# Two-layer batched graph network with degree normalization and softmax-weighted residual output

A Trainium2 kernel in Tile, and a series of changes to it. Each change is traced through the code, then its result is given.

The kernel takes 32 batch elements through two graph layers, with row normalization, degree-scaled adjacency, masking, and a softmax whose weights scale values added to the residual. Most matrix products work on operands held as seven block slots, built by `left_sums` and `right_sums`. `run` steps a product generator and, after each step, executes the calls that a `Plan` registered for that step, in list order. Most transposed operands are made by writing rows to DRAM scratch, reading them back into tiles of tag `"s"`, and applying `nc.vector.transpose`. `tc.manual_schedule(engines=engines)` lists all five engines, so their order is the traced one, while the framework derives waits and slot releases from recorded tile accesses.

## The inputs

The reference program's inputs, by name, type and shape:

~~~text
x: float32 [32, 512, 512]
adj: float32 [32, 512, 512]
nodemask: float32 [32, 512]
L0_gnn_W: float32 [512, 1024]
L1_gnn_Wqk: float32 [512, 1024]
L1_gnn_Wv: float32 [512, 512]
~~~

## The kernel

This version passes the check below. Parts that the changes do not touch are left out, as marked.

~~~python
import math
from contextlib import ExitStack
import concourse.bass as bass
import concourse.tile as tile
from concourse import mybir
from concourse.bass import ts
from concourse.masks import make_identity
from concourse._compat import with_exitstack
from concourse.bass_isa import ReduceOp
F32 = mybir.dt.float32
AF = mybir.ActivationFunctionType
ALU = mybir.AluOpType
AX = mybir.AxisListType
P = 128
DEG_EPS = 1e-6
LN_EPS = 1e-5
@with_exitstack
def kernel_body(
    ctx: ExitStack,
    tc: tile.TileContext,
    x: bass.AP,
    adj: bass.AP,
# ... lines 23 to 27 left out
):
    nc = tc.nc
    B, N, F = x.shape
    C = N // P
    H = F // 2
    Q = 4
    R = 32
    assert N == F == 512 and w0.shape[0] == F and wv.shape[1] == F and B > 3
    scale = 1.0 / math.sqrt(wqk.shape[1] // 2)
    const = ctx.enter_context(tc.tile_pool(name="const", bufs=1))
    big = ctx.enter_context(tc.tile_pool(name="big", bufs=1))
    small = ctx.enter_context(tc.tile_pool(name="small", bufs=2))
    dram = ctx.enter_context(tc.tile_pool(name="dram", bufs=2, space=bass.MemoryType.DRAM))
    ps_m = ctx.enter_context(tc.tile_pool(name="ps_m", bufs=6, space=bass.MemoryType.PSUM))
    ps_r = ctx.enter_context(tc.tile_pool(name="ps_r", bufs=2, space=bass.MemoryType.PSUM))
    LEFT = {1: 0, 2: 1, 3: 2, 4: 3, 5: 4, 6: 5, 7: 6}
    RIGHT = {1: 0, 2: 2, 3: 3, 4: 1, 5: 4, 6: 5, 7: 6}
    LEFT_IN = {1: 0, 2: 2, 3: 1, 4: 3, 5: 4, 6: 5, 7: 6}
    PLACE = {2: 0, 3: 1, 4: 2, 7: 3, 1: 4, 6: 5, 5: 6}
    AT = {p: j for j, p in PLACE.items()}
    ORDER = [1, 2, 6, 5, 7, 3, 4]
    def slots(tag, bufs, name, pool=None):
        return (pool or big).tile([P, 7, 2, H], F32, tag=tag, bufs=bufs, name=name)
    def block(name):
        return big.tile([P, 2, H], F32, tag="tmp", bufs=4, name=name)
    def mm_tile(name):
        return ps_m.tile([P, 2, H], F32, tag="m", name=name)
    def seed_tile(name):
        return ps_r.tile([P, 2, H], F32, tag="r", name=name)
    def add(o, a, b, on=None):
        (on or nc.vector).tensor_tensor(o, a, b, op=ALU.add)
    def sub(o, a, b, on=None):
        (on or nc.vector).tensor_tensor(o, a, b, op=ALU.subtract)
    def copy(o, i):
        nc.scalar.activation(o, i, AF.Copy)
    def left_sums(s, on=None):
        return [
            lambda: add(s(4), s(2), s(3), on), lambda: sub(s(6), s(0), s(2), on),
            lambda: sub(s(5), s(4), s(0), on), lambda: sub(s(2), s(1), s(5), on),
        ]
    def right_sums(s, on=None):
        return [
            lambda: sub(s(4), s(1), s(0), on), lambda: sub(s(6), s(3), s(1), on),
            lambda: sub(s(5), s(3), s(4), on), lambda: sub(s(1), s(2), s(5), on),
        ]
    def of(t):
        return lambda i: t[:, i]
# ... lines 75 to 87 left out
        def m(k, p, first):
            for n, (lt, rt) in enumerate(terms):
                block_product(k, p, lt, rt, first and n == 0)
                yield
# ... lines 92 to 129 left out
    def right(t):
        return lambda k: t[:, RIGHT[k]]
    def run(phase, n, plan):
        for i in range(n):
            if phase is not None:
                next(phase)
            for f in plan.get(i, []):
                f()
        if phase is not None:
            assert next(phase, "end") == "end"
    class Later:
        def __init__(self, tiles, c):
            self.tiles, self.c = tiles, c
        def __getitem__(self, k):
            return self.tiles[self.c][k]
    class Plan(dict):
        def at(self, n, f, *args):
            self.setdefault(n, []).append(lambda: f(*args))
    def by_rows(src):
        t = src.rearrange("(q c r) f -> q r c f", q=Q, c=C)
        return [t[q] for q in range(Q)]
    def load_rows(t, src):
        for q, rows in enumerate(by_rows(src)):
            nc.sync.dma_start(out=t[q * R:(q + 1) * R, :, :], in_=rows)
    def half_tile(name):
        return big.tile([P, 2, 512], F32, tag="n", bufs=2, name=name)
    one_queue, two_queues = (nc.sync, nc.sync), (nc.sync, nc.scalar)
    def half_rows(t, src, h, queues=one_queue):
        for q, rows in enumerate(by_rows(src)):
            queues[q % 2].dma_start(out=t[q * R:(q + 1) * R, :, :], in_=rows[:, 2 * h:2 * h + 2, :])
    def exchange(src, name, t=None, queues=one_queue):
        if t is None:
            t = big.tile([P, 8, P], F32, tag="s", bufs=2, name=name)
        for q in range(Q):
            queues[q % 2].dma_start(
                out=t[q * R:(q + 1) * R, :, :], in_=src[:, :, ts(q, P)].rearrange("k r j -> r k j")
            )
        return t
    mhalf = const.tile([P, C], F32, name="mhalf")
    nc.vector.memset(mhalf, -0.5)
    X, AT_, DEG, W, Y, H1M, H1T, U, TV, HT = ({} for _ in range(10))
    def xu_tile(name):
        return big.tile([P, C * 512], F32, tag="xu", bufs=2, name=name)
    def room_x(b):
        t = xu_tile(f"xu_{b}")
        X[b] = t.rearrange("p (c f) -> p c f", c=C)
        U[b] = t.rearrange("p (k i f) -> p k i f", k=4, i=2)
    def load_x(b):
        room_x(b)
        load_rows(X[b], x[b])
    def norm_tiles(name):
        k = name[0]
        mv = small.tile([P, C, 2], F32, tag=f"mv{k}", name=f"mv{name}")
        rstd = small.tile([P, C], F32, tag=f"rstd{k}", name=f"rstd{name}")
        nmr = small.tile([P, C], F32, tag=f"nmr{k}", name=f"nmr{name}")
        return mv, rstd, nmr
    def statistics(src, t, c, name):
        st = small.tile([P, 6], F32, tag="st", bufs=4, name=f"st{name}_{c}")
        nc.vector.bn_stats(st, src)
        nc.vector.bn_aggr(t[0][:, c, :], st)
    def variance(t, a=0, b=C):
        mv, rstd, nmr = t
        nc.vector.tensor_scalar(rstd[:, a:b], mv[:, a:b, 1], LN_EPS, None, op0=ALU.add)
        nc.gpsimd.tensor_tensor(rstd[:, a:b], rstd[:, a:b], mhalf[:, a:b], op=ALU.pow)
    def shift(t, a=0, b=C):
        mv, rstd, nmr = t
        nc.vector.scalar_tensor_tensor(
            nmr[:, a:b], mv[:, a:b, 0], -1.0, rstd[:, a:b], op0=ALU.mult, op1=ALU.mult
        )
    def normalize(o, i, t, c):
        nc.scalar.activation(o, i, AF.Relu, scale=t[1][:, c:c + 1], bias=t[2][:, c:c + 1])
    def scratch(tag, name):
        return dram.tile([C, P, 512], F32, tag=tag, name=name)
    def halves(d):
        return d.rearrange("(h c) (q r) j -> h (c q) r j", h=2, q=Q)
    class Turned:
        def __init__(self, tag, b):
            self.d = scratch(f"d{tag}", f"d{tag}_{b}")
            self.tag, self.b = tag, b
            self.s = {}
        def read(self, h):
            self.s[h] = exchange(halves(self.d)[h], f"s{self.tag}_{self.b}_{h}")
        def turn(self, h, dst):
            o = dst[:, 2 * h:2 * h + 2, :, :].rearrange("p a b (k r) -> p k (a b) r", r=R)
            nc.vector.transpose(o, self.s.pop(h).rearrange("p k (c r) -> p k c r", r=R))
        def turn_slot(self, h, a, slot):
            o = slot.rearrange("p (b k r) -> p k b r", b=2, r=R)
            nc.vector.transpose(o, self.s[h][:, :, ts(a, 2 * R)].rearrange("p k (c r) -> p k c r", r=R))
    class FrontH:
        def __init__(self, b):
            self.b = b
            self.to = Turned("hT", b)
            self.t = norm_tiles(f"0_{b}")
            self.n = {}
        def load(self, h, t=None):
            self.n[h] = half_tile(f"n_{self.b}_{h}") if t is None else t
            half_rows(self.n[h], x[self.b], h)
        def stats(self, c):
            statistics(self.n[c // 2][:, c % 2, :], self.t, c, f"0_{self.b}")
        def write(self, c):
            v = self.n[c // 2][:, c % 2, :]
            normalize(v, v, self.t, c)
            nc.sync.dma_start(out=self.to.d[c], in_=v)
        def turn(self, h):
            self.to.turn(h, HT.get(self.b, hT))
        def sums(self, i):
            left_sums(of(HT.get(self.b, hT)))[i]()
    class FrontA:
        def __init__(self, b):
            self.b = b
            self.to = Turned("aT", b)
            DEG[b] = small.tile([P, C], F32, tag="deg", bufs=4, name=f"deg_{b}")
            self.rdeg = small.tile([P, C], F32, tag="rdeg", name=f"rdeg_{b}")
            self.n = {}
        def load(self, h):
            self.n[h] = half_tile(f"a_{self.b}_{h}")
            half_rows(self.n[h], adj[self.b], h)
        def sum(self, c):
            v = self.n[c // 2][:, c % 2, :]
            nc.scalar.activation(v, v, AF.Copy, accum_out=DEG[self.b][:, c:c + 1])
        def degrees(self, h):
            v = DEG[self.b][:, 2 * h:2 * h + 2]
            nc.vector.tensor_scalar(v, v, DEG_EPS, None, op0=ALU.max)
            nc.vector.reciprocal(self.rdeg[:, 2 * h:2 * h + 2], v)
        def factor(self):
            W[self.b] = small.tile([P, C], F32, tag="wd", bufs=3, name=f"wd_{self.b}")
            nc.gpsimd.tensor_tensor(W[self.b], DEG[self.b], mraw[:, :, self.b], op=ALU.mult)
        def write(self, c):
            v = self.n[c // 2][:, c % 2, :]
            nc.scalar.activation(v, v, AF.Copy, scale=self.rdeg[:, c:c + 1])
            nc.sync.dma_start(out=self.to.d[c], in_=v)
        def turn(self, h):
            if h == 0 and self.b not in AT_:
                AT_[self.b] = slots("aT", 1, f"aT_{self.b}")
            self.to.turn(h, AT_[self.b])
        def sums(self, i):
            left_sums(of(AT_[self.b]))[i]()
    class FrontH1:
        def __init__(self, b):
            self.b = b
            self.to = Turned("h1T", b)
            self.t = norm_tiles(f"1_{b}")
            self.x1 = dram.tile([P, 2048], F32, tag="dx1", name=f"dx1_{b}")
            self.raw = {}
        def stats(self, c):
            statistics(X[self.b][:, c, :], self.t, c, f"1_{self.b}")
        def keep(self):
            nc.sync.dma_start(out=self.x1, in_=X[self.b].rearrange("p c f -> p (c f)"))
        def rows(self, c):
            return H1M[self.b][:, 2 * (c // 2):2 * (c // 2) + 2, c % 2, :]
        def write(self, c, t=None):
            if c == 0:
                H1M[self.b] = slots("yh", 1, f"h1m_{self.b}")
            self.raw[c] = self.rows(c) if t is None else t
            normalize(self.raw[c], X[self.b][:, c, :].rearrange("p (a f) -> p a f", a=2), self.t, c)
            nc.sync.dma_start(out=self.to.d[c].rearrange("p (a f) -> p a f", a=2), in_=self.raw[c])
        def mask(self, c):
            nc.scalar.activation(self.rows(c), self.raw[c], AF.Copy, scale=mraw[:, c, self.b:self.b + 1])
        def masked_sums(self, i):
            right_sums(of(H1M[self.b]))[i]()
        def turn(self, h):
            if h == 0:
                H1T[self.b] = big.tile([P, 7, 7, P], F32, tag="h1T", bufs=1, name=f"h1T_{self.b}")
            for a in range(2):
                self.to.turn_slot(h, a, H1T[self.b][:, 2 * h + a, 0:4, :].rearrange("p i f -> p (i f)"))
        def sums(self, i):
            left_sums(lambda s: H1T[self.b][:, s, 0:4, :])[i]()
        def inner_sums(self, i):
            swap = {0: 0, 1: 2, 2: 1, 3: 3, 4: 4, 5: 5, 6: 6}
            left_sums(lambda n: H1T[self.b][:, :, swap[n], :])[i]()
    class Stream:
        def __init__(self):
            self.d = dram.tile([7, P, 2, H], F32, tag="dw1", bufs=1, name="dw1")
            self.tiles = []
            self.n = 0
        def load(self):
            k = ORDER[self.n % 7]
            t = big.tile([P, 2, H], F32, tag="w1", bufs=4, name=f"w1_{self.n}")
            nc.sync.dma_start(out=t, in_=self.d[RIGHT[k]])
            self.tiles.append((k, t))
            self.n += 1
        def take(self, k):
            want, t = self.tiles.pop(0)
            assert want == k
            return t
    def into(t):
        def finish(r, c, o, p, s):
            if s is None:
                copy(t[:, 2 * r + c, :, :], p)
            else:
                add(o, p, s)
        return (lambda r, c: t[:, 2 * r + c, :, :]), finish
    def layer0_y(b):
        if b not in Y:
            Y[b] = slots("yh", 1, f"y_{b}")
        return product(f"y_{b}", [(HT.get(b, hT), right(w2R))], *into(Y[b]), sooner=b < 2)
    def layer0_out(b, w1):
        def place(r, c):
            return block(f"o_{b}_{r}{c}")
        def finish(r, c, o, p, s):
            dst = X[b][:, 2 * r:2 * r + 2, ts(c, H)]
            if s is not None:
                add(o, p, s)
                p = o
            nc.vector.scalar_tensor_tensor(dst, p, 0.0, dst, op0=ALU.max, op1=ALU.add)
        return product(f"o_{b}", [(HT.get(b, hT), w1), (AT_[b], right(Y[b]))], place, finish)
    def layer1_u(b):
        return product(f"u_{b}", [(AT_[b], right(H1M[b]))], *into(U[b]), seed=b + 1 == B)
    def layer1_tv(b):
# ... lines 339 to 356 left out
        def part(o, n):
            first = [0, 4, 8, 10][n] + (2 if n < 2 else 3) * (o % 2)
            return t[:, o // 2, :, first:first + min(2, 7 - 2 * n), :].rearrange("p w b f -> p w (b f)")
        def parts(k, banks, first, use):
            for half in m(k, banks, first):
                yield
                for n in half:
                    use(n, banks[n][:, :, 0:P * min(2, 7 - 2 * n)])
        def keep(o):
            return lambda n, p: copy(part(o, n), p)
        def plus(o):
            return lambda n, p: add(part(o, n), p, part(o, n))
        pp, pr, pq, m5 = {}, {}, {}, {}
        def keep5(n, p):
            m5[n] = block(f"m5_tv_{b}_{n}")[:, :, 0:P * min(2, 7 - 2 * n)]
            copy(m5[n], p)
# ... lines 373 to 375 left out
        yield from parts(5, pq, True, keep5)
        yield from parts(7, pp, False, lambda n, p: add(part(3, n), p, m5[n]))
        yield from parts(3, pq, False, plus(1))
        yield from parts(4, pp, False, keep(2))
    def layer1_one(b, which):
# ... lines 381 to 397 left out
        def part(o, n):
            rows = t[:, o // 2, which]
            if n == 0:
                return rows[:, 0:8, :].rearrange("p (n c i) f -> p n c i f", n=2, c=2)[:, :, o % 2]
            return rows[:, 8 + 3 * (o % 2):11 + 3 * (o % 2), :]
        def like(n, p):
            if n == 0:
                return p.rearrange("p (n i f) -> p n i f", n=2, i=2)
            return p[:, 0:3 * P].rearrange("p (i f) -> p i f", f=P)
        def parts(k, banks, first, use):
            for n in m(k, banks, first):
                yield
                use(n, like(n, banks[n]))
        def keep(o):
            return lambda n, p: copy(part(o, n), p)
        def plus(o):
            return lambda n, p: add(part(o, n), p, part(o, n))
        pp, pr, pq, m5 = {}, {}, {}, {}
        def keep5(n, p):
            m5[n] = like(n, block(f"m5_w_{which}_{b}_{n}").rearrange("p a f -> p (a f)"))
            copy(m5[n], p)
# ... lines 419 to 421 left out
        yield from parts(5, pq, True, keep5)
        yield from parts(7, pp, False, lambda n, p: add(part(3, n), p, m5[n]))
        yield from parts(3, pq, False, plus(1))
        yield from parts(4, pp, False, keep(2))
    def whole(b, which):
        lt = H1T[b][:, :, 0:4, :].rearrange("p s (d r) f -> p s d (r f)", d=2)
        def rt(k):
            return mvR[:, RIGHT[k], 0:4, which, :].rearrange("p (d e) f -> p d e f", d=2)
        return lt, rt
    def layer1_t(b):
        t = TV[b] = tv
        def rows(r, c):
            return t[:, r, 0, 0:8, :].rearrange("p (a i) f -> p a i f", a=2)[:, :, 2 * c:2 * c + 2, :]
        def finish(r, c, o, p, s):
            p = p.rearrange("p a (i f) -> p a i f", i=2)
            if s is None:
                copy(rows(r, c), p)
            else:
                add(rows(r, c), p, s.rearrange("p a (i f) -> p a i f", i=2))
        return product(f"t_{b}", [whole(b, 0)], lambda r, c: rows(r, c).rearrange("p a i f -> p a (i f)"), finish, seed=True)
    def layer1_v(b, post):
        lt, rt = whole(b, 1)
# ... lines 444 to 475 left out
    class Post:
        def __init__(self, b, f1):
            self.b, self.f1 = b, f1
            self.acc = small.tile([P, C], F32, tag="acc", name=f"acc_{b}")
            self.w = small.tile([P, C], F32, tag="w", name=f"w_{b}")
            self.e = small.tile([P, C], F32, tag="e", name=f"e_{b}")
            self.sm = small.tile([P, C], F32, tag="sm", name=f"sm_{b}")
            for n in ("top", "gtop", "ntop", "es", "gs", "rs"):
                setattr(self, n, small.tile([P, 1], F32, tag=n, name=f"{n}_{b}"))
            self.n = {}
        def recombine(self, i, rows, which, on=None):
            def s(j):
                p = PLACE[j]
                first, step = (4 + p, 3) if p >= 4 else (4 * (p // 2) + p % 2, 2)
                t = TV[self.b][:, :, which, first:first + step + 1:step, :]
                return t if rows is None else t[:, rows]
            o, x1, x2 = [(2, 1, 2), (1, 1, 6), (5, 1, 5), (3, 5, 3), (6, 1, 7), (7, 5, 7), (4, 6, 4)][i]
            add(s(o), s(x1), s(x2), on)
        def row(self, c, which):
            return TV[self.b][:, c // 2, which, 4 * (c % 2):4 * (c % 2) + 4, :].rearrange("p i f -> p (i f)")
        def dot(self, c):
            v = self.row(c, 0).rearrange("p (a f) -> p a f", a=2)
            u = U[self.b][:, 2 * (c // 2):2 * (c // 2) + 2, c % 2, :]
            nc.vector.scalar_tensor_tensor(
                v, v, 1.0, u, op0=ALU.mult, op1=ALU.mult, accum_out=self.acc[:, c:c + 1]
            )
        def scores(self):
            nc.vector.tensor_tensor(self.w, self.acc, W[self.b], op=ALU.mult)
            nc.vector.tensor_reduce(self.top, self.w, AX.X, ALU.max)
        def maximum(self):
            nc.gpsimd.partition_all_reduce(self.gtop, self.top, channels=P, reduce_op=ReduceOp.max)
        def shift(self):
            nc.vector.tensor_scalar(self.ntop, self.gtop, -1.0, None, op0=ALU.mult)
        def exponents(self):
            nc.scalar.activation(self.e, self.w, AF.Exp, bias=self.ntop)
        def row_sum(self):
            nc.vector.tensor_reduce(self.es, self.e, AX.X, ALU.add)
            nc.gpsimd.partition_all_reduce(self.gs, self.es, channels=P, reduce_op=ReduceOp.add)
        def weights(self):
            nc.vector.reciprocal(self.rs, self.gs)
            nc.vector.tensor_scalar(self.sm, self.e, self.rs, None, op0=ALU.mult)
        def apply(self, c):
            v = self.row(c, 1)
            nc.scalar.activation(v, v, AF.Copy, scale=self.sm[:, c:c + 1])
        def half(self, h):
            return TV[self.b][:, h, 1, 0:8, :].rearrange("p i f -> p (i f)")
        def add_x1(self, h):
            nc.gpsimd.dma_start(out=self.half(h), in_=self.f1.x1[:, ts(h, 1024)], accum_op=ALU.add)
        def load_x1(self):
            self.o = xu_tile(f"out_{self.b}").rearrange("p (c f) -> p c f", c=C)
            nc.sync.dma_start(out=self.o.rearrange("p c f -> p (c f)"), in_=self.f1.x1)
        def plus(self, r, c, v):
            for a in range(2):
                o = self.o[:, 2 * r + a, ts(c, H)]
                nc.vector.scalar_tensor_tensor(
                    o, v[:, a, :], self.sm[:, 2 * r + a:2 * r + a + 1], o, op0=ALU.mult, op1=ALU.add
                )
        def store_block(self, r, c):
            for q, dst in enumerate(by_rows(out[self.b])):
                (nc.scalar if q % 2 else nc.sync).dma_start(
                    out=dst[:, 2 * r:2 * r + 2, ts(c, H)], in_=self.o[q * R:(q + 1) * R, 2 * r:2 * r + 2, ts(c, H)]
                )
        def store(self, h):
            v = self.half(h).rearrange("p (c f) -> p c f", c=2)
            for q, dst in enumerate(by_rows(out[self.b])):
                nc.sync.dma_start(out=dst[:, 2 * h:2 * h + 2, :], in_=v[q * R:(q + 1) * R])
    wide = const.tile([P, 14, 2, H], F32, name="wide")
    w2R, hT = wide[:, 0:7], wide[:, 7:14]
    tv = const.tile([P, 2, 2, 14, P], F32, name="tv")
    def weight_source(src):
        return src.rearrange("(k r) j -> k r j", r=R)
    def turn_right(t, h, k, dst):
        nc.vector.transpose(
            dst[:, 2 * k + h, :, :].rearrange("p b (k r) -> p k b r", r=R),
            t[:, :, ts(k, 2 * R)].rearrange("p k (c r) -> p k c r", r=R),
        )
    def turn_ordered(t, d, dst):
        nc.vector.transpose(
            dst[:, :, ts(d, P)].rearrange("p a (k r) -> p k a r", r=R),
            t.rearrange("p k (a r) -> p k a r", r=R),
        )
    def turn_natural(t, h, dst):
        nc.vector.transpose(
            dst[:, :, ts(h, H)].rearrange("p a (k r) -> p k a r", r=R),
            t.rearrange("p k (a r) -> p k a r", r=R),
        )
    mraw = const.tile([P, C, B], F32, name="mraw")
    def in_order(t):
        return t.rearrange("p (c q r) -> p q c r", c=C, q=Q)
    def natural(t):
        return t.rearrange("p (q c r) -> p q c r", c=C, q=Q)
    held = {}
    def turn_chunk(src, c, name):
        p = held[name, c] = mm_tile(f"{name}_{c}").rearrange("p a f -> p (a f)")
        for k in range(C):
            nc.tensor.transpose(p[:, ts(k, P)], src[:, ts(k, P)], held["identity"])
    def keep_chunk(dst, c, name, by=copy):
        by(
            dst[:, 2 * (c // 2):2 * (c // 2) + 2, :, ts(c % 2, P)],
            held.pop((name, c)).rearrange("p (a b i) -> p a b i", a=2, b=2),
        )
    FH, FA, F1 = {}, {}, {}
    stream = Stream()
    mv_shape = [P, 7, 7, 2, P]
    def mv_tile(name):
        return big.tile(mv_shape, F32, tag="mv", bufs=1, name=name)
    def start():
        late = big.tile([P, 7, 7, P], F32, tag="h1T", bufs=1, name="late").rearrange("p s i f -> p (s i f)")
        identity = held["identity"] = late[:, 5120:5248]
        make_identity(nc, identity)
        still = late[:, 5248:5248 + 512]
        nc.vector.memset(still, 0.0)
        mv = mv_tile("mv")
        room = mv.rearrange("p s i a f -> p (s i a f)")
        spread = tv.rearrange("p r w n f -> p (r w n f)")
        HT[1] = spread[:, 3584:7168].rearrange("p (s b f) -> p s b f", s=7, b=2)
        w1R = spread[:, 0:3584].rearrange("p (s b f) -> p s b f", s=7, b=2)
        def rows16(n):
            return room[:, n:n + 2048].rearrange("p (k f) -> p k f", f=P)
        sq, sk, s1 = rows16(0), rows16(2048), rows16(7168)
        wk_rows = weight_source(wqk[:, F:2 * F])
        wq_rows = wqk[:, 0:F].rearrange("(q c r) j -> c q r j", q=Q, c=C)
        exchange(wk_rows[0:8], "swk_0", sk[:, 0:8], two_queues)
        for d in range(C):
            exchange(wq_rows[d], f"swq_{d}", sq[:, 4 * d:4 * d + 4], two_queues)
        exchange(wk_rows[8:16], "swk_1", sk[:, 8:16], two_queues)
        room_x(0)
        for h in range(2):
            half_rows(X[0][:, 2 * h:2 * h + 2, :], x[0], h, two_queues)
        s2 = []
        for h in range(2):
            s2.append(exchange(weight_source(w0[:, F:2 * F])[8 * h:8 * h + 8], f"sw2_{h}", None, two_queues))
        fa = FA[0] = FrontA(0)
        fa.load(0)
        fa.load(1)
        exchange(weight_source(w0[:, 0:F]), "sw1", s1)
        fh = FH[1] = FrontH(1)
        wqT = late[:, 0:2048].rearrange("p (c f) -> p c f", c=C)
        wkT = late[:, 2048:4096].rearrange("p (c f) -> p c f", c=C)
        mask_sb, mask_by = late[:B, 4096:4608], late[:B, 4608:5120]
        spare = mm_tile("spare").rearrange("p a f -> p (a f)")
        for n in range(5):
            nc.tensor.matmul(spare, still[:, 0:P], still, start=True, stop=True)
        t = norm_tiles("0_0")
        h0 = hT
        def chunk(c):
            return block(f"h_{c}").rearrange("p a f -> p (a f)")
        v = {}
        def normal(c):
            v[c] = chunk(c)
            nc.scalar.activation(
                in_order(v[c]), natural(X[0][:, c, :]), AF.Relu, scale=t[1][:, c:c + 1], bias=t[2][:, c:c + 1]
            )
        def multiply(d, h):
            if h == 0:
                held["m", d] = mm_tile(f"pm_{d}")
            for a in range(C):
                nc.tensor.matmul(
                    held["m", d][:, h, :], wqT[:, a, ts(d, P)], wkT[:, a, ts(h, H)],
                    start=(a == 0), stop=(a == C - 1), skip_group_check=True,
                )
        def place(d, which, src):
            nc.scalar.activation(
                mv[:, 2 * (d // 2):2 * (d // 2) + 2, 2 * (d % 2):2 * (d % 2) + 2, which, :],
                src.rearrange("p (a b f) -> p a b f", a=2, b=2), AF.Copy, scale=1.0 if which else scale,
            )
        def place_m(d):
            place(d, 0, held["m", d].rearrange("p a f -> p (a f)"))
        turn_natural(sk[:, 0:8], 0, wkT)
        for d in range(C):
            turn_ordered(sq[:, 4 * d:4 * d + 4], d, wqT)
        turn_natural(sk[:, 8:16], 1, wkT)
        for h in range(2):
            for c in (2 * h, 2 * h + 1):
                statistics(X[0][:, c, :], t, c, "0_0")
            variance(t, 2 * h, 2 * h + 2)
            shift(t, 2 * h, 2 * h + 2)
        for h in range(2):
            for k in range(2):
                turn_right(s2[h], h, k, w2R)
        for d in range(C):
            multiply(d, 0)
        multiply(0, 1)
# ... lines 659 to 673 left out
        for h in range(2):
            fh.load(h, late[:, 1024 * h:1024 * (h + 1)].rearrange("p (c f) -> p c f", c=2))
        nc.sync.dma_start(out=mask_sb, in_=nodemask)
        wvN = xu_tile("wvN").rearrange("p (c f) -> p c f", c=C)
        load_rows(wvN, wv)
        r2, l0 = right_sums(of(w2R)), left_sums(of(h0))
        a0 = AT_[0] = slots("aT", 1, "aT_0")
        AT_[1] = a0
        rows = {}
        def scale_a(c):
            rows[c] = block(f"a_{c}").rearrange("p a f -> p (a f)")
            nc.scalar.activation(
                in_order(rows[c]), natural(fa.n[c // 2][:, c % 2, :]), AF.Copy, scale=fa.rdeg[:, c:c + 1]
            )
        p = Plan()
# ... lines 689 to 695 left out
        for f in (r2[1], l0[1], r2[3], l0[3]):
            p.at(1, f)
        p.at(1, fa.sum, 0)
        p.at(1, fa.sum, 1)
        p.at(2, fa.degrees, 0)
        p.at(2, fa.sum, 2)
        p.at(2, fa.sum, 3)
        p.at(3, fa.degrees, 1)
        r1 = right_sums(of(w1R))
        for h in range(2):
# ... lines 706 to 720 left out
        def outer(s):
            return mv[:, s, 0:4, :, :].rearrange("p i a f -> p (i a f)")
        def inner(s):
            return mv[:, :, s, :, :].rearrange("p s a f -> p s (a f)")
        weights = [right_sums(outer)[k] for k in range(4)] + [right_sums(inner)[k] for k in range(4)]
        def mask_order():
            nc.vector.tensor_copy(in_order(mask_by), natural(mask_sb))
        def mask_turn():
            m = held["pmk"] = mm_tile("pmk").rearrange("p a f -> p (a f)")[:, 0:C * B].rearrange("p (c b) -> p c b", c=C)
            for c in range(C):
                nc.tensor.transpose(m[:, c, :], mask_by[:, ts(c, P)], identity[:B, :B])
        def mask_keep():
            copy(mraw, held["pmk"])
        fb = FA[1] = FrontA(1)
        p = Plan()
        p.at(0, keep_chunk, a0, 2, "a")
        p.at(0, turn_chunk, Later(rows, 3), 3, "a")
        p.at(1, keep_chunk, a0, 3, "a")
        p.at(1, fb.load, 0)
        p.at(1, fb.load, 1)
        la = left_sums(of(a0))
        def keep_w1(slot):
            nc.sync.dma_start(out=stream.d[slot], in_=w1R[:, slot])
        for slot in (0, 1, 3):
            p.at(2, keep_w1, slot)
        p.at(2, la[0])
        p.at(2, la[2])
        for c in range(C):
            p.at(2, fh.stats, c)
            p.at(2, lambda c=c: place(c, 1, wvN[:, c, :]))
        p.at(2, variance, fh.t)
        p.at(3, la[1])
        p.at(3, la[3])
        p.at(3, shift, fh.t)
        for c in range(C):
            p.at(5 + c // 2, fh.write, c)
        p.at(5, mask_order)
        for k in range(3):
            p.at(5, weights[k])
        p.at(6, fh.to.read, 0)
        p.at(6, fh.to.read, 1)
        for slot in (2, 4, 5, 6):
            p.at(6, keep_w1, slot)
        p.at(7, mask_turn)
        p.at(8, mask_keep)
        p.at(6, weights[3])
        for h in range(2):
            for c in (2 * h, 2 * h + 1):
                p.at(6 + c, fb.sum, c)
                p.at(9 + c, fb.write, c)
            p.at(7 + 2 * h, fb.degrees, h)
            p.at(7 + 2 * h, weights[4 + h])
        p.at(10, fh.turn, 0)
        p.at(11, fh.turn, 1)
        p.at(11, fh.sums, 0)
        p.at(13, fh.sums, 2)
        fd = FH[2] = FrontH(2)
        for h in range(2):
            p.at(13, fd.load, h)
        f = F1[0] = FrontH1(0)
        p.at(12, f.stats, 0)
        p.at(12, f.stats, 1)
        p.at(12, variance, f.t, 0, 2)
        run(layer0_out(0, right(w1R)), 14, p)
        def write(c):
            f.write(c, block(f"h1_{f.b}_{c}"))
        Y[1] = w1R
        p = Plan()
        p.at(0, shift, f.t, 0, 2)
        p.at(0, fh.sums, 1)
        p.at(0, f.stats, 2)
        p.at(0, f.stats, 3)
        p.at(0, variance, f.t, 2, 4)
        p.at(0, fh.sums, 3)
        p.at(0, shift, f.t, 2, 4)
        p.at(1, write, 0)
        p.at(1, write, 1)
        p.at(1, f.keep)
        p.at(4, write, 2)
        p.at(4, write, 3)
        for c in range(C):
            p.at(2 + 3 * (c // 2), f.mask, c)
        p.at(5, f.to.read, 0)
        p.at(5, f.to.read, 1)
        for k in (0, 2, 1, 3):
            p.at(6, f.masked_sums, k)
        for n in range(4):
            p.at(6, stream.load)
        run(layer0_y(1), 7, p)
        p = Plan()
        for c in range(C):
            p.at(0, fd.stats, c)
        p.at(0, variance, fd.t)
        p.at(1, f.turn, 0)
        p.at(1, fb.to.read, 0)
        p.at(1, f.turn, 1)
        p.at(1, fb.to.read, 1)
        p.at(1, load_x, 1)
        p.at(1, FA[0].factor)
        p.at(2, weights[6])
        r1 = right_sums(of(Y[1]))
        p.at(4, fb.turn, 0)
        p.at(4, r1[0])
        p.at(4, shift, fd.t)
        p.at(4, r1[2])
        for c in range(C):
            p.at(5, fd.write, c)
        for k in range(4):
            p.at(5 + k // 2, f.sums, k)
        run(layer1_u(0), 7, p)
        return weights[7:], mv
    engines = {
        mybir.EngineType.PE, mybir.EngineType.Activation, mybir.EngineType.DVE, mybir.EngineType.SP,
        mybir.EngineType.Pool,
    }
    with tc.manual_schedule(engines=engines):
        weights, mvR = start()
        post = None
        for i in range(1, B):
            more, last = i + 1 < B, i + 1 == B
            f = F1[i] = FrontH1(i)
            p = Plan()
            for n in range(3):
                p.at(2 * n + 1, stream.load)
            right_y = right_sums(of(Y[i]))
            if i == 1:
                p.at(0, FA[1].turn, 1)
                for k in (0, 2):
                    p.at(0, FA[1].sums, k)
            else:
                p.at(0, right_y[0])
                p.at(0, right_y[2])
            for k in (1, 3):
                p.at(2 + 2 * (k // 2), FA[i].sums, k)
                p.at(2 + 2 * (k // 2), right_y[k])
            if i == 1:
                fa = FA[2] = FrontA(2)
                p.at(1, fa.load, 0)
                p.at(3, FH[2].to.read, 0)
                p.at(3, fa.load, 1)
                for h in range(2):
                    for c in range(2):
                        p.at([9, 9, 10, 11][2 * h + c], fa.sum, 2 * h + c)
                        p.at(12 + h, fa.write, 2 * h + c)
                    p.at([10, 11][h], fa.degrees, h)
                for k, g in enumerate(weights):
                    p.at(6 + k, g)
                FH[3] = FrontH(3)
                p.at(13, FH[3].load, 0)
                p.at(13, FH[3].load, 1)
            f1 = F1[i - 1]
            if i > 1:
                for k in range(4):
                    p.at(k // 2, f1.sums, k)
            if post is not None:
                for c in range(C):
                    p.at(2 + c, post.apply, c)
                p.at(3, post.add_x1, 0)
                p.at(5, post.add_x1, 1)
                p.at(9, post.store, 0)
                p.at(11, post.store, 1)
            for k in range(4):
                p.at(2 + k, f1.inner_sums, k)
            if 1 < i and i + 2 < B:
                fh = FH[i + 2]
                late = i == 2
                if late:
                    p.at(3, fh.load, 0)
                    p.at(5, fh.load, 1)
                for c in range(C):
                    p.at((6 if late else 3) + c, fh.stats, c)
                    p.at([11, 12, 13, 13][c] if late else 10 + c, fh.write, c)
                p.at(9 if late else 7, variance, fh.t)
                p.at(10 if late else 9, shift, fh.t)
            if more:
                th = FH[i + 1]
                p.at(6 if i == 2 else 4, th.to.read, 1)
                p.at(11, th.turn, 0)
            if 1 < i and i + 2 < B:
                fa = FA[i + 2] = FrontA(i + 2)
                p.at(12, fa.load, 0)
            p.at(12, f.stats, 0)
            p.at(12, f.stats, 1)
            p.at(13, variance, f.t, 0, 2)
            run(layer0_out(i, stream.take), 14, p)
            post = Post(i - 1, F1[i - 1])
            p = Plan()
            p.at(0, f.stats, 2)
            p.at(0, shift, f.t, 0, 2)
            p.at(0, f.stats, 3)
            p.at(1, variance, f.t, 2, 4)
            if last:
                p.at(1, FA[i].factor)
            p.at(3, shift, f.t, 2, 4)
            for c in range(C):
                p.at([2, 3, 5, 6][c], f.write, c)
                p.at(8 + c, f.mask, c)
            p.at(1, f.keep)
            for k in range(4):
                p.at([10, 12, 12, 12][k], f.masked_sums, k)
            if 1 < i and i + 2 < B:
                p.at(1, fa.load, 1)
                for h in range(2):
                    for c in range(2):
                        p.at(4 + 4 * h + 2 * c, fa.sum, 2 * h + c)
                    p.at(8 + 4 * h, fa.degrees, h)
            if i == 1:
                fa = FA[3] = FrontA(3)
                p.at(11, fa.load, 0)
                p.at(13, fa.load, 1)
                fh = FH[3]
                for c in range(C):
                    p.at(4 + c, fh.stats, c)
                    p.at(9 + c, fh.write, c)
                p.at(7, variance, fh.t)
                p[9].insert(0, lambda t=fh.t: shift(t))
            if more:
                p.at(3, th.turn, 1)
                for k in range(4):
                    p.at(5 + k // 2, th.sums, k)
            p.at(8, f.to.read, 0)
            p.at(9, f.to.read, 1)
            if not last:
                for k in range(7):
# ... lines 945 to 959 left out
            if more:
                p.at(0, f.turn, 0)
                p.at(1, f.turn, 1)
                p.at(2, FA[i + 1].to.read, 0)
                p.at(3, FA[i + 1].to.read, 1)
                for n in range(4):
                    p.at(0, stream.load)
            if more:
                for k in range(7):
# ... lines 969 to 973 left out
                if i == 1:
                    for c in range(C):
                        p.at(3 + c, fa.sum, c)
                    p.at(5, fa.degrees, 0)
                elif i + 2 < B:
                    for c in range(C):
                        p.at(c, fa.write, c)
                if 1 < i and i + 3 < B:
                    FH[i + 3] = FrontH(i + 3)
                    p.at(6, FH[i + 3].load, 0)
            else:
                p.at(0, f.turn, 0)
                p.at(1, post.shift)
                p.at(1, post.exponents)
                p.at(1, post.row_sum)
                p.at(1, f.turn, 1)
                p.at(2, post.weights)
                for k in range(4):
                    p.at(2 + k // 2, f.sums, k)
                p.at(3, lambda: add(mvR[:, :, 1], mvR[:, :, 4], mvR[:, :, 0]))
                for k in range(4):
                    p.at(5 + k // 2, post.recombine, k, None, 1)
            run(layer1_u(i), 7, p)
            if more:
                p = Plan()
                fb = FA[i + 1]
                p.at(2, fb.turn, 0)
                p.at(3, fb.turn, 1)
                p.at(4, fb.sums, 0)
                p.at(4, fb.sums, 2)
                p.at(1, load_x, i + 1)
                p.at(0, post.shift)
                p.at(1, post.exponents)
                p.at(2, post.row_sum)
                p.at(4, post.weights)
                for k in range(7):
                    p.at(3 + k // 2, post.recombine, k, None, 1)
                p.at(2, FA[i].factor)
                if i == 1:
                    p.at(0, fa.degrees, 1)
                    for c in range(C):
                        p.at(2 + c, fa.write, c)
                    FH[4] = FrontH(4)
                elif i + 3 < B:
                    p.at(0, FH[i + 3].load, 1)
                if i + 2 < B:
                    p.at(5, FH[i + 2].to.read, 0)
                run(layer0_y(i + 1), 7, p)
        final = Post(B - 1, F1[B - 1])
        p = Plan()
        for k in range(4, 7):
# ... lines 1025 to 1039 left out
        p.at(2, post.store, 1)
        p.at(1, final.shift)
        p.at(1, final.exponents)
        p.at(1, final.row_sum)
        p.at(2, final.weights)
        run(layer1_v(B - 1, final), 7, p)
_INS = ['x', 'adj', 'nodemask', 'L0_gnn_W', 'L1_gnn_Wqk', 'L1_gnn_Wv']
_OUTS = [((32, 512, 512), 'float32')]
def kernel(**inputs):
# ... lines 1049 to 1055 left out
    for name in _INS:
        a = _np.ascontiguousarray(inputs[name])
        arrays[f"in_{name}_dram"] = a
        args.append(nc.dram_tensor(f"in_{name}_dram", a.shape, _mybir.dt.from_np(a.dtype), kind="ExternalInput").ap())
    for i, (shape, dtype) in enumerate(_OUTS):
        dt = _mybir.dt.from_np(_np.dtype(dtype))
        args.append(nc.dram_tensor(f"out_{i}_dram", shape, dt, kind="ExternalOutput").ap())
# ... lines 1063 to 1068 left out
~~~

## The check

Each version is built for the chip and then run in the instruction-level simulator with its race detector on. The run must end, and the outputs must be finite and agree with the reference within bounds. A version can fail by a data race (a PSUM bank conflict among them), a semaphore race, a deadlock, NaN or inf, wrong values, a read of memory that it has not written, or a refusal by the build. The simulator fills memory that was never written with NaN and refuses most reads of bytes that still belong to an earlier tile. Tile gives a tile its slot at its first write; tiles of one tag take their slots in the order in which the code first writes them, while other ready work may be reordered; a deadlock over slots is found when the kernel is built.

## Change 1, to the kernel above

~~~diff
--- before.py
+++ after.py
@@ -847,6 +847,10 @@
                 p.at(0, FA[1].turn, 1)
                 for k in (0, 2):
                     p.at(0, FA[1].sums, k)
+                th = FH[2]
+                p.at(0, shift, th.t)
+                for c in range(C):
+                    p.at(1 + c, th.write, c)
             else:
                 p.at(0, right_y[0])
                 p.at(0, right_y[2])
~~~

In the first pass of the main loop, the change adds a `shift` of `FH[2].t` and four `th.write` calls to the `layer0_out(1)` plan, at steps 0 to 4. Two things are to be checked: whether each chunk of `FH[2].n` goes through `normalize` exactly once before `to.read`, and whether the last access to `FH[2].n` precedes the `fa.load` that takes its slot of tag `"n"`.

The `layer1_u(0)` plan in `start()` already holds `p.at(4, shift, fd.t)` and `p.at(5, fd.write, c)` with `fd = FH[2]`, and `write` normalizes `v` in place. The added `th.write` calls therefore normalize each chunk a second time and store that into `to.d[c]`. This is a fault of values, but it shows only in a run, and the build comes first.

`half_tile` uses tag `"n"` with `bufs=2`, and both slots are held by `FH[2].n[0]` and `FH[2].n[1]`. Step 1 traces `th.write(0)` and then `fa.load(0)`, whose first `nc.sync.dma_start` needs a slot. Chunk 1 of `n[0]` is accessed again at step 2, and chunks 2 and 3 of `n[1]` at steps 3 and 4. Each access ends in `nc.sync.dma_start(out=self.to.d[c], in_=v)`.

The scheduled engines include SP, so these stores stand behind the load on the sync queue. The load waits for a slot, both slots wait for their stores, and the stores wait behind the load. No slot of the two can come free.

Verdict: it deadlocks.

Result: the version deadlocked.

~~~text
DeadlockException: Deadlock detected!
Tile a_2_0_785 (needed by I-786, InstDMACopy from kernel.py::159) is waiting for a slot of tag 'n' of pool 'big' (bufs=2); all of that tag's slots are held by n_2_0_560, n_2_1_565.
If the tiles on a line above must be live at the same time, raise bufs= for their tag or give some of them another tag.
  line 1067, in kernel: with _tile.TileContext(nc) as tc:
~~~

## Change 2, to the kernel above

~~~diff
--- before.py
+++ after.py
@@ -774,6 +774,8 @@
         p.at(11, fh.turn, 1)
         p.at(11, fh.sums, 0)
         p.at(13, fh.sums, 2)
+        p.at(13, lambda: shift(F1[0].t, 0, 2))
+        p.at(13, fh.sums, 1)
         fd = FH[2] = FrontH(2)
         for h in range(2):
             p.at(13, fd.load, h)
@@ -786,38 +788,38 @@
             f.write(c, block(f"h1_{f.b}_{c}"))
         Y[1] = w1R
         p = Plan()
-        p.at(0, shift, f.t, 0, 2)
-        p.at(0, fh.sums, 1)
         p.at(0, f.stats, 2)
         p.at(0, f.stats, 3)
         p.at(0, variance, f.t, 2, 4)
         p.at(0, fh.sums, 3)
-        p.at(0, shift, f.t, 2, 4)
         p.at(1, write, 0)
         p.at(1, write, 1)
         p.at(1, f.keep)
-        p.at(4, write, 2)
-        p.at(4, write, 3)
-        for c in range(C):
-            p.at(2 + 3 * (c // 2), f.mask, c)
-        p.at(5, f.to.read, 0)
-        p.at(5, f.to.read, 1)
-        for k in (0, 2, 1, 3):
-            p.at(6, f.masked_sums, k)
+        p.at(1, shift, f.t, 2, 4)
+        for c in range(2):
+            p.at(2, f.mask, c)
+        p.at(3, write, 2)
+        p.at(3, write, 3)
+        for c in range(2, 4):
+            p.at(3, f.mask, c)
+        p.at(4, f.to.read, 0)
+        p.at(4, f.to.read, 1)
+        for k in range(4):
+            p.at(5, f.masked_sums, k)
+        p.at(6, weights[6])
         for n in range(4):
             p.at(6, stream.load)
         run(layer0_y(1), 7, p)
         p = Plan()
-        for c in range(C):
-            p.at(0, fd.stats, c)
-        p.at(0, variance, fd.t)
-        p.at(1, f.turn, 0)
-        p.at(1, fb.to.read, 0)
+        p.at(0, f.turn, 0)
+        p.at(0, fb.to.read, 0)
         p.at(1, f.turn, 1)
         p.at(1, fb.to.read, 1)
         p.at(1, load_x, 1)
         p.at(1, FA[0].factor)
-        p.at(2, weights[6])
+        for c in range(C):
+            p.at(2 + c // 2, fd.stats, c)
+        p.at(3, variance, fd.t)
         r1 = right_sums(of(Y[1]))
         p.at(4, fb.turn, 0)
         p.at(4, r1[0])
~~~

The change re-times work in `start()`: both `shift` calls of `F1[0]`, its reads, some of its writes, masks and turns, plus `fh.sums(1)`, `weights[6]` and the `fd` statistics, move within and among three plans. Two things are to be checked: whether each half of `nmr` is computed after its `rstd` and before the `write` calls using it, and whether each `fb.to.read` follows the `f.turn` that frees its slot of tag `"s"`.

Step 12 of `layer0_out(0)` runs `f.stats` for chunks 0 and 1, then `variance` on columns 0 to 2. The lambda at step 13 runs `shift(F1[0].t, 0, 2)`, and `F1[0]` is bound before `run` starts. `write(0)` and `write(1)` come at step 1 of `layer0_y(1)`. For columns 2 to 4, `variance` is at step 0, `shift` at step 1, and `write(2)` and `write(3)` at step 3. Each half of `nmr` thus follows its `rstd` and precedes its readers. The masks at steps 2 and 3 follow the writes that fill `raw`, and `masked_sums` follow at step 5.

Tag `"s"` has two slots, held by the two `f.to.read` tiles from step 4. In `layer1_u(0)`, step 0 registers `f.turn(0)` before `fb.to.read(0)`, and step 1 registers `f.turn(1)` before `fb.to.read(1)`. Each turn makes both `turn_slot` reads of its tile, so each read finds a slot whose accessors are all traced earlier. `fh.sums(1)` still precedes `fh.sums(3)`, `weights[6]` still follows `weights[4]`, and the `fd` statistics at steps 2 and 3 precede `shift` at step 4.

Verdict: it passes the check.

Result: the version passed the check.

## Change 3, on top of change 2

~~~diff
--- before.py
+++ after.py
@@ -862,13 +862,13 @@
                 p.at(3, fa.load, 1)
                 for h in range(2):
                     for c in range(2):
-                        p.at([9, 9, 10, 11][2 * h + c], fa.sum, 2 * h + c)
-                        p.at(12 + h, fa.write, 2 * h + c)
-                    p.at([10, 11][h], fa.degrees, h)
+                        p.at(7 + 2 * h + c, fa.sum, 2 * h + c)
+                        p.at(9 + 2 * h + c, fa.write, 2 * h + c)
+                    p.at(8 + 2 * h, fa.degrees, h)
                 for k, g in enumerate(weights):
                     p.at(6 + k, g)
                 FH[3] = FrontH(3)
-                p.at(13, FH[3].load, 0)
+                p.at(12, FH[3].load, 0)
                 p.at(13, FH[3].load, 1)
             f1 = F1[i - 1]
             if i > 1:
~~~

The change moves the sums, degrees and writes of `FA[2]` to earlier steps of the `layer0_out(1)` plan, and `FH[3].load(0)` from step 13 to step 12. Two things are to be checked: whether each `fa.degrees` falls after both sums of its half and before that half's in-place writes, and whether all accesses to `FA[2].n[0]` precede the `FH[3].load(0)` that reuses its slot of tag `"n"`.

The index `7 + 2 * h + c` puts the sums of chunks 0 to 3 at steps 7, 8, 9 and 10, and `9 + 2 * h + c` puts the writes at 9, 10, 11 and 12. `fa.degrees` stands at 8 and 10, registered after the inner loop of its half. Step 8 therefore runs `fa.sum(1)` and then `fa.degrees(0)`, with `fa.write(0)` at step 9. Step 10 runs `fa.write(1)`, `fa.sum(3)` and `fa.degrees(1)`, with `fa.write(2)` at step 11. Both `DEG` columns of a half exist when its reciprocal is taken, and every sum sees raw rows.

Both slots of tag `"n"` hold `FA[2].n[0]` and `FA[2].n[1]`, loaded at steps 1 and 3. The last access to `n[0]` is the store of `fa.write(1)` at step 10, two steps ahead of `FH[3].load(0)` at 12. The last access to `n[1]` is the store of `fa.write(3)` at step 12, ahead of `FH[3].load(1)` at 13. Each load waits only on accesses already traced, so the slots come free.

Verdict: it passes the check.

Result: the version passed the check.

## Change 4, to the kernel above

~~~diff
--- before.py
+++ after.py
@@ -613,6 +613,9 @@
         wqT = late[:, 0:2048].rearrange("p (c f) -> p c f", c=C)
         wkT = late[:, 2048:4096].rearrange("p (c f) -> p c f", c=C)
         mask_sb, mask_by = late[:B, 4096:4608], late[:B, 4608:5120]
+        nc.sync.dma_start(out=mask_sb, in_=nodemask)
+        wvN = xu_tile("wvN").rearrange("p (c f) -> p c f", c=C)
+        load_rows(wvN, wv)
         spare = mm_tile("spare").rearrange("p a f -> p (a f)")
         for n in range(5):
             nc.tensor.matmul(spare, still[:, 0:P], still, start=True, stop=True)
~~~

The change issues the `mask_sb` load, a `wvN` tile and its `load_rows` early in `start()`, while the same lines further down remain. Two things are to be checked: whether the second `wvN` can get one of the two slots of tag `"xu"` when `xu_0` and the first `wvN` have come before it, and whether `mask_sb` holds `nodemask`, with both loads complete, when `mask_order` reads it.

`xu_tile` has tag `"xu"` and `bufs=2`. `room_x(0)` and its `half_rows` give one slot to `xu_0`, and the first `load_rows(wvN, wv)` gives the other to the early `wvN`. That early tile has four accessors, its four `nc.sync` loads, and no printed line reads it before the name is rebound. Its release needs only those loads, so the second `wvN` gets that slot from the free pool while `xu_0` stays live. `place(c, 1, wvN[:, c, :])` looks up the name when the plan runs, so it reads the second tile.

`mask_sb` is `late[:B, 4096:4608]`. `wqT` and `wkT` end at column 4096, `mask_by` begins at 4608, and `FH[1].n` in `late` takes columns 0 to 2048. The two loads put the same `nodemask` into the same bytes. The Trainium skill's DMA page says that queue order alone does not order two DMAs, but the framework records the write after write and makes the second wait. `mask_order` at step 5 of `layer0_out(0)` reads after the second load, so it gets finished data.

Verdict: it passes the check.

Result: the version passed the check.

## Change 5, to the kernel above

~~~diff
--- before.py
+++ after.py
@@ -610,6 +610,8 @@
         fa.load(1)
         exchange(weight_source(w0[:, 0:F]), "sw1", s1)
         fh = FH[1] = FrontH(1)
+        for h in range(2):
+            fh.load(h, room[:, 9216 + 1024 * h:9216 + 1024 * (h + 1)].rearrange("p (c f) -> p c f", c=2))
         wqT = late[:, 0:2048].rearrange("p (c f) -> p c f", c=C)
         wkT = late[:, 2048:4096].rearrange("p (c f) -> p c f", c=C)
         mask_sb, mask_by = late[:B, 4096:4608], late[:B, 4608:5120]
~~~

The change loads both halves of `x[1]` into `room[:, 9216:11264]` right after `FH[1]` is created, while the later `fh.load` into `late` remains. Two things are to be checked: whether those columns of `room` are clear of `s1` and ordered against the `weights` sums that write `mv`, and whether `fh.n` names bytes that hold raw `x[1]` when `fh.stats` and `fh.write` use it.

`s1` is `rows16(7168)`, columns 7168 to 9216 of `room`; `sq` and `sk` end at 4096. The new loads take 9216 to 11264 of 12544. An outer slot of `mv` has 7 * 2 * 128 = 1792 columns, so these bytes lie in slot 5 (8960 to 10752) and the start of slot 6. `place` writes only outer slots 0 to 3. `weights[1]` writes inner positions 0 to 3 of slot 6, and `weights[2]` those of slot 5, from slots 1, 3 and 4. `weights[4]`, `weights[5]` and `weights[6]` write inner positions 4, 6 and 5. The borrowed bytes are all overwritten before any sum reads them, and the recorded write after write makes the sums wait for the loads.

`fh.load` sets `self.n[h]`, and the later call with `late[:, 1024 * h:1024 * (h + 1)]` replaces that entry and loads `x[1]` from DRAM again. `fh.stats` at step 2 and `fh.write` at steps 5 and 6 of `layer0_out(0)` come after it. They look up `self.n` when called, so they use the raw rows in `late`.

Verdict: it passes the check.

Result: the version passed the check.

## Change 6, on top of change 2

~~~diff
--- before.py
+++ after.py
@@ -774,7 +774,6 @@
         p.at(11, fh.turn, 1)
         p.at(11, fh.sums, 0)
         p.at(13, fh.sums, 2)
-        p.at(13, lambda: shift(F1[0].t, 0, 2))
         p.at(13, fh.sums, 1)
         fd = FH[2] = FrontH(2)
         for h in range(2):
@@ -790,6 +789,7 @@
         p = Plan()
         p.at(0, f.stats, 2)
         p.at(0, f.stats, 3)
+        p.at(0, shift, f.t, 0, 2)
         p.at(0, variance, f.t, 2, 4)
         p.at(0, fh.sums, 3)
         p.at(1, write, 0)
~~~

The change moves the `shift` of columns 0 to 2 of `F1[0].t` from step 13 of `layer0_out(0)` to step 0 of `layer0_y(1)`, between `f.stats` and `variance`. Two things are to be checked: whether `nmr[:, 0:2]` is computed from finished `rstd[:, 0:2]` before `write(0)` and `write(1)` read it, and whether the statistics and `variance` of columns 2 to 4 leave columns 0 to 2 intact.

Step 12 of `layer0_out(0)` runs `f.stats` for chunks 0 and 1 and then `variance` on columns 0 to 2. That call adds `LN_EPS` on `nc.vector` and applies `ALU.pow` on `nc.gpsimd`. Step 0 of `layer0_y(1)` registers `f.stats(2)`, `f.stats(3)`, `shift` on columns 0 to 2, then `variance` on columns 2 to 4. `f` is still `F1[0]` there. `shift` reads `rstd[:, 0:2]` after the traced pow, and the framework turns that cross-engine read into a wait. `write(0)` and `write(1)` are registered at step 1, so they read a finished `nmr[:, 0:2]`.

`statistics` writes `t[0][:, c, :]`, so in `F1[0].t` chunks 2 and 3 touch only `mv[:, 2, :]` and `mv[:, 3, :]`. `variance` with `a=2, b=4` writes only `rstd[:, 2:4]`. `shift` on the first half reads `mv[:, 0:2, 0]` and `rstd[:, 0:2]`, disjoint columns. The second half keeps its own chain: `variance` at step 0, `shift` at step 1, `write(2)` and `write(3)` at step 3. Both halves carry the values the version it starts from gave them.

Verdict: it passes the check.

Result: the version passed the check.

## Change 7, on top of change 2

~~~diff
--- before.py
+++ after.py
@@ -768,8 +768,8 @@
             for c in (2 * h, 2 * h + 1):
                 p.at(6 + c, fb.sum, c)
                 p.at(9 + c, fb.write, c)
-            p.at(7 + 2 * h, fb.degrees, h)
-            p.at(7 + 2 * h, weights[4 + h])
+            p.at(7 + h, fb.degrees, h)
+            p.at(7 + h, weights[4 + h])
         p.at(10, fh.turn, 0)
         p.at(11, fh.turn, 1)
         p.at(11, fh.sums, 0)
~~~

The change moves `fb.degrees(1)` and `weights[5]` from step 9 to step 8 of the `layer0_out(0)` plan, leaving `fb.degrees(0)` and `weights[4]` at step 7. Two things are to be checked: whether `weights[5]` reads slices of `mv` that the earlier `weights` sums have completed, and whether `fb.sum` has written both columns of `DEG[1][:, 2:4]` before `fb.degrees(1)` reads them.

`weights[5]` is the second `right_sums(inner)` entry, `sub(s(6), s(3), s(1), on)`, over all seven outer slots. The outer sums `weights[0]` to `weights[2]` run at step 5 and `weights[3]` at step 6, so inner positions 1 and 3 are complete at step 8. It reads nothing that `weights[4]` writes, so this place holds.

`fb.sum(c)` is registered at `6 + c`: chunk 2 at step 8 and chunk 3 at step 9. Each call fills one column through `accum_out=DEG[self.b][:, c:c + 1]`. With `7 + h`, `fb.degrees(1)` now stands at step 8, after `fb.sum(2)` but one step before `fb.sum(3)`. Its `tensor_scalar` takes `DEG[1][:, 2:4]`, where column 2 is written and column 3 is not. A read's wait for its data can only cover writes traced earlier, so nothing holds the vector engine for the later accumulation.

The read meets a column of `DEG[1]` that was never written. A chip would be harmed too: `rdeg[:, 3:4]` would come from leftover bytes, and `fb.write(3)` at step 12 scales its rows by it.

Verdict: it reads memory that it has not written, or goes out of bounds.

Result: the version read memory that it had not written, or went out of bounds.

~~~text
RuntimeError: Attempt to read data for sbuf tensor deg_1_370 (id: 41) accessed memory that's partially uninitialized
~~~
